# Linear attention, quantised FFN, WKV mixing and routed expert FFN

A Trainium2 kernel in raw Bass, and a series of changes to it. Each change is traced through the code, then its result is given.

Three stages A, B and C (attention, a block-quantised FFN, and WKV time mixing with router logits) run as a software pipeline over tiles of 256 tokens, and `pipeline` gives each compute engine its list of steps with lags 0, 1 and 2. Routing then gives every token row a slot, Pool scatters the rows into `slots_dram`, and the expert FFN runs over `BLOCKS` blocks of 128 slots. In that block loop `sp` loads `xb` in a ring of four, the tensor engine transposes and multiplies with the expert's `w1` and `w2`, the activation engine copies and applies tanh, Vector gates and normalises, and Pool computes the inverse deviation and scatters `yb` to the output. Most block buffers are kept in pairs chosen by block parity. Ordering between engines is by explicit semaphores, and so is most ordering between instructions of one engine, where `Chain` and counters such as `d_dve` and `d_pool` number the instructions to wait for.

## The inputs

The reference program's inputs, by name, type and shape:

~~~text
L0_attn_hidden_states: float32 [1, 2048, 128]
L0_attn_queries_weight: float32 [128, 128]
L0_ffn_w_gate: float32 [352, 128]
L0_ffn_w_up: float32 [352, 128]
L0_ffn_w_down: float32 [128, 352]
L1_attn_time_mix_k: float32 [1, 1, 128]
L1_attn_time_mix_v: float32 [1, 1, 128]
L1_attn_time_mix_r: float32 [1, 1, 128]
L1_attn_time_decay: float32 [128]
L1_attn_time_first: float32 [128]
L1_attn_Wk: float32 [128, 128]
L1_attn_Wv: float32 [128, 128]
L1_attn_Wr: float32 [128, 128]
L1_attn_Wo: float32 [128, 128]
L1_ffn_router_w: float32 [128, 8]
L1_ffn_router_b: float32 [8]
L1_ffn_w1: float32 [8, 128, 1024]
L1_ffn_w2: float32 [8, 512, 128]
~~~

## The kernel

This version passes the check below. Parts that the changes do not touch are left out, as marked.

~~~python
from contextlib import ExitStack
import concourse.bass as bass
from concourse import mybir
F32 = mybir.dt.float32
BF16 = mybir.dt.bfloat16
U32 = mybir.dt.uint32
I32 = mybir.dt.int32
ALU = mybir.AluOpType
ACT = mybir.ActivationFunctionType
AX = mybir.AxisListType
P = 128
D = 128
HEADS, HD = 16, 8
SUB = 2
TT = SUB * P
I_FF = 352
QB = 16
F_CHUNKS = [(0, 128), (128, 128), (256, 96)]
E_N, FFN = 8, 512
FC = FFN // P
EPS = 1e-5
HALF_BITS = 0.5
EXP_MASK = 0x7F800000
ROUND_MAGIC = 1.5 * 2.0 ** 22
TIES_DOWN = 1.0 - 2.0 ** -22
ROW = D + 4
COL_PROB, COL_TOKEN = D, D + 1
class Chain:
    def __init__(self, eng, sem, per_tile):
        self.eng, self.sem, self.per_tile, self.n, self.last = eng, sem, per_tile, 0, None
        self.t = 0
    def tile(self, t):
        assert self.n in (0, self.per_tile), self.n
        self.t, self.n = t, 0
    def did(self, ins, sem=None):
        if sem is None:
            self.n += 1
            ins.then_inc(self.sem, 1)
            self.last = (self.sem, self.t * self.per_tile + self.n)
        else:
            ins.then_inc(sem, 1)
            self.last = (sem, self.t + 1)
    def after(self):
        self.eng.wait_ge(*self.last)
def mk_seq(nc, a):
    x_in, out = a["hidden_states"], a["out"]
    N = x_in.shape[0]
    TILES = N // TT
    COLS = N // P
    BLOCKS = COLS + E_N - 1
    SLOTS = BLOCKS * P
    with ExitStack() as ctx:
        def sb(name, shape, dt=F32):
            return ctx.enter_context(nc.sbuf_tensor(name, shape, dt))
        def sem(name):
            return ctx.enter_context(nc.semaphore(name))
        bank = [ctx.enter_context(nc.psum_tensor(f"bank{i}", [P, 512], F32)) for i in range(8)]
        TZ_LO, TZ_HI, BANK_A, BANK_SUM, BANK_GATE, BANK_UP, BANK_B, BANK_C = bank
        ident = sb("ident", [P, P])
        tri = sb("tri", [P, P])
        tri_strict = sb("tri_strict", [P, P], BF16)
        ones_bf = sb("ones_bf", [P, P], BF16)
        head_mask = sb("head_mask", [P, D])
        minus_half = sb("minus_half", [P, 2])
        eps2 = sb("eps2", [P, 2])
        carrier = sb("carrier", [P, 1])
        wq = sb("wq", [D, D])
        w_raw = sb("w_raw", [P, 6 * D + I_FF])
        w_v = sb("w_v", [P, 6 * D + I_FF])
        w_m = sb("w_m", [P, 6 * D + I_FF])
        NWB = (6 * D + I_FF) // QB
        w_sc = sb("w_sc", [P, 3, NWB])
# ... lines 73 to 159 left out
        blk_cmp = sb("blk_cmp", [1, BLOCKS, E_N])
        blk_e = sb("blk_e", [1, BLOCKS])
        blk_ei = sb("blk_ei", [1, BLOCKS], I32)
        xb = [sb(f"xb{i}", [P, ROW]) for i in range(4)]
        xbT = [sb(f"xbT{i}", [D, P]) for i in range(2)]
        tha = [sb(f"tha{i}", [P, FFN]) for i in range(2)]
        ag = [sb(f"ag{i}", [P, FFN]) for i in range(2)]
        hh = [sb(f"hh{i}", [P, FFN]) for i in range(2)]
        hhT = sb("hhT", [P, FC, P])
        rd = [sb(f"rd{i}", [P, D]) for i in range(2)]
        yb = [sb(f"yb{i}", [P, D]) for i in range(2)]
        tok_u = [sb(f"tok_u{i}", [P, 1], U32) for i in range(2)]
        slots_dram = nc.dram_tensor("slots_dram", [SLOTS, ROW], F32).ap()
        S = {n: sem(n) for n in (
            "w_loaded", "w2_loaded", "x_loaded0", "x_loaded1", "consts", "const_chain", "filler_made", "filler_stored",
            "w_padded", "w_quant_chain", "w_quantised", "w_transposed", "w_ready", "w_folded", "decay_made",
            "a_dve", "a_pool", "xT_mm", "xT_ready", "st_ready", "z0_ready", "z1_ready", "mask_ready", "qq_mm",
# ... lines 177 to 179 left out
            "rb_ready", "mv_b", "rs_b", "x2_ready",
            "c_dve", "c_pool", "c_act", "x2T_mm", "x2T_ready", "kv_mm", "kv_ready", "r_mm", "tr_ready", "pp_ready",
            "arg_out_ready", "arg_st_ready", "e_ready", "in_ready", "frac_ready", "wkv_ready", "y_ready", "o_mm",
            "rc_ready", "mv_c", "rs_c", "x3_ready", "x3T_mm", "x3T_ready", "lg_mm", "bank_c_free",
            "x3_kept0", "x3_kept1",
            "r_dve", "r_act", "r_top", "r_exp", "r_onehot", "rank_mm", "slots_made", "rows_made", "dispatched",
            "d_dve", "d_carrier", "d_pool", "xb_loaded0", "xb_loaded1", "xb_loaded2", "xb_loaded3", "xbT_mm", "xbT_ready",
            "h_mm", "tha_ready", "hh_ready", "hhT_mm", "hhT_ready", "y_mm", "mv_d", "rs_d", "yb_ready", "rd_ready",
            "tok_ready", "stored0", "stored1",
        )}
        x_loaded = [S["x_loaded0"], S["x_loaded1"]]
        x3_kept = [S["x3_kept0"], S["x3_kept1"]]
        xb_loaded = [S[f"xb_loaded{i}"] for i in range(4)]
# ... lines 193 to 201 left out
        block = ctx.enter_context(nc.Block())
        def pipeline(eng, steps, start=lambda stage, t: None):
            lag = {"A": 0, "B": 1, "C": 2}
            def one(t_of, par_of, active):
                for stage in active:
                    start(stage, t_of(stage))
                for stage, step in steps:
                    if stage in active:
                        step(t_of(stage), par_of(stage))
            def peeled(r):
                one(lambda st: r - lag[st], lambda st: (r - lag[st]) % 2,
                    [st for st in "ABC" if 0 <= r - lag[st] < TILES])
            peeled(0)
            peeled(1)
            with eng.Fori(0, TILES // 2 - 1) as i:
                r2 = i * 2 + 2
                for k in range(2):
                    one(lambda st: r2 + (k - lag[st]), lambda st: (k - lag[st]) % 2, "ABC")
            peeled(TILES)
            peeled(TILES + 1)
        @block.sync
        def _(sp):
            x_v = x_in.rearrange("(t s p) d -> t p s d", s=SUB, p=P)
            def load_x(t, par):
                sp.dma_start(xa[par][:, :, :], x_v[t] if isinstance(t, int)
                             else x_v[bass.ds(t, 1)].rearrange("o p s d -> p (o s) d")).then_inc(x_loaded[par], 16)
            load_x(0, 0)
            load_x(1, 1)
# ... lines 230 to 247 left out
            sp.wait_ge(S["filler_made"], 3)
            sp.dma_start(slots_dram.rearrange("(p b) w -> p b w", p=P), filler[:, :].unsqueeze(1).broadcast_to([P, BLOCKS, ROW])).then_inc(S["filler_stored"], 16)
            sp.dma_start(w1[:, :, :], a["w1"].rearrange("e d f -> d e f")).then_inc(S["w2_loaded"], 16)
            sp.dma_start(w2[:, :, :, :], a["w2"].rearrange("e (k p) d -> p e k d", p=P)).then_inc(S["w2_loaded"], 16)
            def next_x(t, par):
                sp.wait_ge(S["ra_ready"], t + 1)
                load_x(t + 2, par)
            def keep_x3(t, par):
                sp.wait_ge(S["x3_ready"], t + 1)
                sp.dma_start(rows[:, bass.ds(t * SUB, SUB), 0:D], x3[par][:, :, :]).then_inc(x3_kept[par], 16)
            next_x(0, 0)
            next_x(1, 1)
# ... lines 260 to 267 left out
            for k in range(2):
                keep_x3(TILES - 2 + k, k)
            def load_block(b, ring):
                sp.dma_start(xb[ring][:, :], slots_dram[bass.ds(b * P, P), :]).then_inc(xb_loaded[ring], 16)
            sp.wait_ge(S["dispatched"], 16 * COLS)
            for b in range(4):
                load_block(b, b)
            with sp.Fori(0, (BLOCKS - 4) // 4) as i:
                b4 = i * 4
                for k in range(4):
                    sp.wait_ge(S["rd_ready"], b4 + k + 1)
                    load_block(b4 + (k + 4), k)
            for b in range((BLOCKS - 4) // 4 * 4, BLOCKS - 4):
                sp.wait_ge(S["rd_ready"], b + 1)
                load_block(b + 4, b % 4)
            for par in range(2):
                sp.wait_ge(stored[par], 16 * ((BLOCKS - par + 1) // 2))
        @block.gpsimd
        def _(gp):
            gp.memset(ident[:, :], 0.0).then_inc(S["const_chain"], 1)
            gp.memset(tri[:, :], 1.0).then_inc(S["const_chain"], 1)
            gp.memset(tri_strict[:, :], 1.0).then_inc(S["const_chain"], 1)
            gp.memset(head_mask[:, :], 1.0).then_inc(S["const_chain"], 1)
            gp.memset(minus_half[:, :], -0.5).then_inc(S["const_chain"], 1)
            gp.memset(eps2[:, :], EPS).then_inc(S["const_chain"], 1)
            gp.wait_ge(S["const_chain"], 6)
            gp.affine_select(out=ident[:, :], in_=ident[:, :], compare_op=ALU.not_equal, fill=1.0, base=0,
                             pattern=[[-1, P]], channel_multiplier=1).then_inc(S["consts"], 1)
            gp.affine_select(out=tri[:, :], in_=tri[:, :], compare_op=ALU.is_ge, fill=0.0, base=0,
                             pattern=[[1, P]], channel_multiplier=-1).then_inc(S["consts"], 1)
            gp.affine_select(out=tri_strict[:, :], in_=tri_strict[:, :], compare_op=ALU.is_ge, fill=0.0, base=-1,
                             pattern=[[1, P]], channel_multiplier=-1).then_inc(S["consts"], 1)
            hm = head_mask[:, :].rearrange("p (h j) -> p h j", j=HD)
            gp.affine_select(out=hm, in_=hm, compare_op=ALU.is_ge, fill=0.0, base=0,
                             pattern=[[-HD, HEADS], [0, HD]], channel_multiplier=1).then_inc(S["const_chain"], 1)
            gp.wait_ge(S["const_chain"], 7)
            gp.affine_select(out=hm, in_=hm, compare_op=ALU.is_ge, fill=0.0, base=HD - 1,
                             pattern=[[HD, HEADS], [0, HD]], channel_multiplier=-1).then_inc(S["consts"], 1)
            gp.wait_ge(S["consts"], 4)
            a_chain = Chain(gp, S["a_pool"], 2)
            b_chain = Chain(gp, S["b_pool"], 4)
            c_chain = Chain(gp, S["c_pool"], 2)
            chains = {"A": a_chain, "B": b_chain, "C": c_chain}
            def rstd(chain, k):
                chain.did(gp.tensor_tensor(ve[k][:, :], mv[k][:, :, 1], eps2[:, :], ALU.add))
                chain.after()
                chain.did(gp.tensor_tensor(rs[k][:, :], ve[k][:, :], minus_half[:, :], ALU.pow), S["rs_" + k])
            def a_outer(t, par):
                gp.wait_ge(x_loaded[par], t * 8 + 8 * (2 - par))
                for s in range(SUB):
                    if not (isinstance(t, int) and t == 0):
                        gp.wait_ge(tz_mm[s], t)
                    xh = xa[par][:, s, :].rearrange("p (h i) -> p h i", i=HD)
                    full = [P, HD, HEADS, HD]
                    left = xh.rearrange("p h i -> p i h").unsqueeze(3).broadcast_to(full)
                    right = xh.unsqueeze(1).broadcast_to(full)
                    ins = gp.tensor_tensor(z[s][:, :, :].rearrange("p i (h j) -> p i h j", j=HD), left, right, ALU.mult)
                    a_chain.did(ins, z_ready[s])
            def a_mask(t, par):
                gp.wait_ge(S["st_ready"], t + 1)
                if not (isinstance(t, int) and t == 0):
                    gp.wait_ge(S["sum_mm"], t)
                a_chain.did(gp.tensor_tensor(masked[0][:, :], state[par][:, :], head_mask[:, :], ALU.mult))
                a_chain.did(gp.tensor_tensor(masked[1][:, :], state_mid[:, :], head_mask[:, :], ALU.mult), S["mask_ready"])
            def a_rstd(t, par):
                gp.wait_ge(S["mv_a"], t + 1)
                rstd(a_chain, "a")
# ... lines 335 to 356 left out
            def b_rstd(t, par):
                gp.wait_ge(S["mv_b"], t + 1)
                rstd(b_chain, "b")
            def c_args(t, par):
                gp.wait_ge(S["pp_ready"], t + 1)
                c_chain.did(gp.tensor_tensor(
                    arg_st[:, :, :], ppkv[par][:, 0:2, 0:TT],
                    ppkv[par][:, 0, 1:TT + 1].unsqueeze(1).broadcast_to([D, 2, TT]), ALU.subtract), S["arg_st_ready"])
            def c_times_v(t, par):
                gp.wait_ge(S["e_ready"], t + 1)
                c_chain.did(gp.tensor_tensor(in_st[:, 0, :], in_st[:, 1, :], ppkv[par][:, 2, 0:TT], ALU.mult))
                c_chain.did(gp.tensor_tensor(in_out[:, 0, :], in_out[:, 1, :], ppkv[par][:, 2, 0:TT], ALU.mult), S["in_ready"])
            def c_wkv(t, par):
                gp.wait_ge(S["frac_ready"], t + 1)
                c_chain.did(gp.tensor_tensor(wkv[:, :], frac[:, 0, :], rden[:, :], ALU.mult), S["wkv_ready"])
            def c_rstd(t, par):
                gp.wait_ge(S["mv_c"], t + 1)
                rstd(c_chain, "c")
            def fill_rows():
                gp.memset(filler[:, :], 0.0).then_inc(S["filler_made"], 1)
                gp.iota(token_f[:, :], pattern=[[P, COLS]], base=0, channel_multiplier=1,
                        allow_small_or_imprecise_dtypes=True).then_inc(S["filler_made"], 1)
                gp.wait_ge(S["filler_made"], 2)
                gp.memset(filler[:, COL_TOKEN:COL_TOKEN + 1], float(2 * N)).then_inc(S["filler_made"], 1)
# ... lines 381 to 384 left out
            ], lambda stage, t: chains[stage].tile(t))
            gp.memset(rows[:, :, COL_TOKEN + 1:ROW], 0.0).then_inc(S["rows_made"], 1)
            gp.tensor_copy(rows[:, :, COL_TOKEN], token_f[:, :]).then_inc(S["rows_made"], 1)
            gp.iota(blk_iota[:, :], pattern=[[1, BLOCKS]], base=0, channel_multiplier=0,
                    allow_small_or_imprecise_dtypes=True).then_inc(S["rows_made"], 1)
            gp.wait_ge(S["rows_made"], 4)
            gp.wait_ge(S["slots_made"], 1)
            for par in range(2):
                gp.wait_ge(x3_kept[par], 16 * (TILES // 2 + 1))
            gp.wait_ge(S["filler_stored"], 16)
            for c in range(COLS):
                gp.indirect_dma_start(
                    out=slots_dram[:, :], out_offset=bass.IndirectOffsetOnAxis(ap=slot_u[:, c:c + 1], axis=0),
                    in_=rows[:, c, :], in_offset=None, bounds_check=SLOTS - 1, oob_is_err=False,
                ).then_inc(S["dispatched"], 16)
            def inverse(b, par):
                gp.wait_ge(S["mv_d"], b + 1)
                gp.tensor_tensor(ve["d"][:, par:par + 1], mv["d"][:, par, 1:2], eps2[:, 0:1], ALU.add).then_inc(S["d_pool"], 1)
                gp.wait_ge(S["d_pool"], b + 1)
                gp.tensor_tensor(rs["d"][:, par:par + 1], ve["d"][:, par:par + 1], minus_half[:, 0:1], ALU.pow).then_inc(S["rs_d"], 1)
            def store(b, par):
                gp.indirect_dma_start(
                    out=out[:, :], out_offset=bass.IndirectOffsetOnAxis(ap=tok_u[par][:, 0:1], axis=0),
                    in_=yb[par][:, :], in_offset=None, bounds_check=N - 1, oob_is_err=False,
                ).then_inc(stored[par], 16)
            inverse(0, 0)
            with gp.Fori(0, BLOCKS // 2) as i:
                b2 = i * 2 + 1
                for k in range(2):
                    gp.wait_ge(S["yb_ready"], b2 + k)
                    inverse(b2 + k, 1 - k)
                    store(b2 + (k - 1), k)
            gp.wait_ge(S["yb_ready"], BLOCKS)
            store(BLOCKS - 1, (BLOCKS - 1) % 2)
        @block.tensor
        def _(pe):
            pe.wait_ge(S["consts"], 4)
            def a_transpose(t, par):
                pe.wait_ge(x_loaded[par], t * 8 + 8 * (2 - par))
                if not (isinstance(t, int) and t == 0):
# ... lines 425 to 431 left out
            def a_project(t, par):
# ... lines 433 to 436 left out
                for s in range(SUB):
                    pe.matmul(BANK_A[:, s * P:(s + 1) * P], xT[:, s * P:(s + 1) * P], wq[:, :], start=True, stop=True)
                pe.matmul(BANK_A[:, TT:2 * TT], wq[:, :], xT[:, :], start=True, stop=True).then_inc(S["qq_mm"], 1)
            def a_prefix(s):
                def step(t, par):
# ... lines 442 to 447 left out
                    pe.matmul(TZ_HI[:, :], tri[:, :], z[s][:, HD // 2:HD, :].rearrange("p i d -> p (i d)"), start=True,
                              stop=True).then_inc(tz_mm[s], 1)
                return step
            def a_sum(s):
                def step(t, par):
# ... lines 453 to 460 left out
                    pe.matmul(o, qq[:, TT + s * P:TT + (s + 1) * P], masked[s][:, :], start=False,
                              stop=True).then_inc(S["sum_mm"] if s else S["sum0_mm"], 1)
                return step
            def b_transpose(t, par):
# ... lines 465 to 470 left out
            def b_gate_up(s):
                def step(t, par):
# ... lines 473 to 479 left out
                    pe.matmul(BANK_GATE[:, 0:I_FF], lhs, w_gu[:, 0, :], start=True, stop=True)
                    pe.matmul(BANK_UP[:, 0:I_FF], lhs, w_gu[:, 1, :], start=True, stop=True).then_inc(gu_mm[s], 1)
                return step
            def b_transpose_h(s):
# ... lines 484 to 500 left out
            def c_transpose(t, par):
                pe.wait_ge(S["x2_ready"], t + 1)
                pe.wait_ge(S["bank_c_free"], t + 1)
                for s in range(SUB):
                    mm = pe.transpose(BANK_C[:, s * P:(s + 1) * P], x2[par][:, s, :], ident[:, :])
                mm.then_inc(S["x2T_mm"], 1)
            def mix(o, w, par):
                pe.matmul(o, w_cur[:, w, :], x2T[par][:, 1:TT + 1], start=True, stop=False)
                return pe.matmul(o, w_prev[:, w, :], x2T[par][:, 0:TT], start=False, stop=True)
            def c_kv(t, par):
                pe.wait_ge(S["x2T_ready"], t + 1)
                mix(BANK_C[:, 0:TT], 0, par)
                mix(BANK_C[:, TT:2 * TT], 1, par).then_inc(S["kv_mm"], 1)
            def c_r(t, par):
                pe.wait_ge(S["kv_ready"], t + 1)
                mix(BANK_C[:, 0:TT], 2, par).then_inc(S["r_mm"], 1)
            def c_out(t, par):
                pe.wait_ge(S["y_ready"], t + 1)
                for s in range(SUB):
                    mm = pe.matmul(BANK_C[:, s * P:(s + 1) * P], yT[:, s * P:(s + 1) * P], wo_half[:, :], start=True, stop=True)
                mm.then_inc(S["o_mm"], 1)
            def c_transpose3(t, par):
                pe.wait_ge(S["x3_ready"], t + 1)
                for s in range(SUB):
                    mm = pe.transpose(BANK_C[:, s * P:(s + 1) * P], x3[par][:, s, :], ident[:, :])
                mm.then_inc(S["x3T_mm"], 1)
            def c_logits(t, par):
                pe.wait_ge(S["x3T_ready"], t + 1)
                for s in range(SUB):
                    mm = pe.matmul(BANK_C[:, s * E_N:(s + 1) * E_N], x3T[:, s * P:(s + 1) * P], router[:, :], start=True, stop=True)
                mm.then_inc(S["lg_mm"], 1)
# ... lines 532 to 549 left out
            for k in range(1, COLS):
                mm = pe.matmul(rank[:, k:COLS, :], ones_bf[:, :], onehot_bf[:, 0:COLS - k, :], start=False, stop=(k == COLS - 1))
            pe.matmul(BANK_B[:, 0:E_N], ones_bf[:, :], count_bf[:, :], start=True, stop=True).then_inc(S["rank_mm"], 1)
            pe.wait_ge(S["slots_made"], 1)
            pe.wait_ge(S["w2_loaded"], 32)
            H_BANKS = [(bank[0], bank[1]), (bank[3], bank[4])]
            BANK_XT, BANK_HT, BANK_Y = bank[5], bank[6], bank[7]
            def up(b, ring, par):
                e = pe.value_load(blk_ei[0:1, bass.ds(b, 1)], min_val=0, max_val=E_N - 1)
                pe.wait_ge(xb_loaded[ring], b * 4 + 4 * (4 - ring))
                if not (isinstance(b, int) and b < 1):
                    pe.wait_ge(S["xbT_ready"], b)
                pe.transpose(BANK_XT[:, 0:P], xb[ring][:, 0:D], ident[:, :]).then_inc(S["xbT_mm"], 1)
                pe.wait_ge(S["xbT_ready"], b + 1)
                if not (isinstance(b, int) and b < 2):
                    pe.wait_ge(S["hh_ready"], b - 1)
                lo, hi = H_BANKS[par]
                w1v = w1[:, :, :].rearrange("p e f -> p (e f)")
                pe.matmul(lo[:, :], xbT[par][:, :], w1v[:, bass.ds(e * (2 * FFN), FFN)], start=True, stop=True)
                pe.matmul(hi[:, :], xbT[par][:, :], w1v[:, bass.ds(e * (2 * FFN) + FFN, FFN)], start=True,
                          stop=True).then_inc(S["h_mm"], 1)
            def down(b, par):
                e = pe.value_load(blk_ei[0:1, bass.ds(b, 1)], min_val=0, max_val=E_N - 1)
                pe.wait_ge(S["hh_ready"], b + 1)
                if not (isinstance(b, int) and b < 1):
                    pe.wait_ge(S["hhT_ready"], b)
                for c in range(FC):
                    mm = pe.transpose(BANK_HT[:, c * P:(c + 1) * P], hh[par][:, c * P:(c + 1) * P], ident[:, :])
                mm.then_inc(S["hhT_mm"], 1)
                pe.wait_ge(S["hhT_ready"], b + 1)
                if not (isinstance(b, int) and b < 1):
                    pe.wait_ge(S["rd_ready"], b)
                w2v = w2[:, :, :, :].rearrange("p e k d -> p (e k d)")
                for c in range(FC):
                    mm = pe.matmul(BANK_Y[:, 0:D], hhT[:, c, :], w2v[:, bass.ds(e * (FC * D) + c * D, D)],
                                   start=(c == 0), stop=(c == FC - 1))
                mm.then_inc(S["y_mm"], 1)
            up(0, 0, 0)
            up(1, 1, 1)
# ... lines 589 to 598 left out
        def _(act):
            b_chain = Chain(act, S["b_act"], 2)
            c_chain = Chain(act, S["c_act"], 5)
            chains = {"B": b_chain, "C": c_chain}
            def a_xT(t, par):
                act.wait_ge(S["xT_mm"], t + 1)
                if not (isinstance(t, int) and t == 0):
                    act.wait_ge(S["qq_mm"], t)
                act.activation(xT[:, :], BANK_A[:, 0:TT], ACT.Copy).then_inc(S["xT_ready"], 1)
            def a_qq(t, par):
                act.wait_ge(S["qq_mm"], t + 1)
                if not (isinstance(t, int) and t == 0):
                    act.wait_ge(S["sum_mm"], t)
                act.activation(qq[:, :], BANK_A[:, :], ACT.Copy).then_inc(S["qq_ready"], 1)
            def b_xqT(t, par):
                act.wait_ge(S["xqT_mm"], t + 1)
                if not (isinstance(t, int) and t == 0):
                    act.wait_ge(gu_mm[1], t)
                act.activation(xqT[:, :], BANK_B[:, 0:TT], ACT.Copy).then_inc(S["xqT_ready"], 1)
            def b_tanh(s):
                def step(t, par):
                    act.wait_ge(gu_mm[s], t + 1)
                    if not (isinstance(t, int) and t == 0):
                        act.wait_ge(h_ready[s], t)
                    act.activation(th[:, s, :], BANK_GATE[:, 0:I_FF], ACT.Tanh, scale=0.5).then_inc(th_ready[s], 1)
                return step
            def b_hT(s):
                def step(t, par):
                    act.wait_ge(hT_mm[s], t + 1)
                    if not (isinstance(t, int) and t == 0):
                        act.wait_ge(S["down_mm"], t)
                    b_chain.did(act.activation(hT[:, s, 0:2, :].rearrange("p c n -> p (c n)"), BANK_B[:, 0:2 * P], ACT.Copy))
                    b_chain.did(act.activation(hT[0:96, s, 2, :], BANK_B[0:96, 2 * P:3 * P], ACT.Copy), hT_ready[s])
                return step
            def c_x2T(t, par):
                act.wait_ge(S["x2T_mm"], t + 1)
                c_chain.did(act.activation(x2T[par][:, 0:1], x2T[1 - par][:, TT:TT + 1], ACT.Copy))
                c_chain.did(act.activation(x2T[par][:, 1:TT + 1], BANK_C[:, 0:TT], ACT.Copy), S["x2T_ready"])
            def c_kv(t, par):
                act.wait_ge(S["kv_mm"], t + 1)
                c_chain.did(act.activation(ppkv[par][:, 1:3, 0:TT], BANK_C[:, :].rearrange("p (w n) -> p w n", w=2),
                                           ACT.Copy), S["kv_ready"])
            def c_r(t, par):
                act.wait_ge(S["r_mm"], t + 1)
                c_chain.did(act.activation(tr[:, :], BANK_C[:, 0:TT], ACT.Tanh, scale=0.5), S["tr_ready"])
            def c_exp(t, par):
                act.wait_ge(S["arg_out_ready"], t + 1)
                act.wait_ge(S["arg_st_ready"], t + 1)
# ... lines 647 to 649 left out
                c_chain.did(act.activation(in_st[:, 1, :], arg_st[:, 1, :], ACT.Exp), S["e_ready"])
            def c_x3T(t, par):
                act.wait_ge(S["x3T_mm"], t + 1)
                c_chain.did(act.activation(x3T[:, :], BANK_C[:, 0:TT], ACT.Copy), S["x3T_ready"])
            def c_lg(t, par):
                act.wait_ge(S["lg_mm"], t + 1)
                c_chain.did(act.activation(logits[:, bass.ds(t * SUB, SUB), :].rearrange("p c e -> p (c e)"),
                                           BANK_C[:, 0:SUB * E_N], ACT.Copy))
                c_chain.did(act.activation(zero8[:, 0:1], zero8[:, 1:2], ACT.Copy), S["bank_c_free"])
# ... lines 659 to 663 left out
            act.wait_ge(S["w_transposed"], 1)
            for g in range(2):
                act.activation(w_gu[:, g, :], [BANK_GATE, BANK_UP][g][:, 0:I_FF], ACT.Copy).then_inc(S["w_ready"], 1)
            act.activation(w_dn[:, 0:2, :].rearrange("p c n -> p (c n)"), BANK_B[:, 0:2 * P], ACT.Copy, scale=0.5).then_inc(S["w_ready"], 1)
            act.activation(w_dn[0:96, 2, :], BANK_B[0:96, 2 * P:3 * P], ACT.Copy, scale=0.5).then_inc(S["w_ready"], 1)
            pipeline(act, [
                ("A", a_xT), ("C", c_x2T), ("A", a_qq), ("C", c_kv), ("B", b_xqT), ("C", c_r), ("B", b_tanh(0)),
                ("C", c_exp), ("B", b_tanh(1)), ("B", b_hT(0)), ("B", b_hT(1)), ("C", c_x3T), ("C", c_lg),
            ], lambda stage, t: chains[stage].tile(t) if stage in chains else None)
            act.wait_ge(S["r_top"], 1)
            act.activation(el[:, :, :], eq[:, :, :], ACT.Exp).then_inc(S["r_exp"], 1)
            H_BANKS = [(bank[0], bank[1]), (bank[3], bank[4])]
            def up(b, par):
                act.wait_ge(S["xbT_mm"], b + 1)
                if not (isinstance(b, int) and b < 2):
                    act.wait_ge(S["h_mm"], b - 1)
                act.activation(xbT[par][:, :], bank[5][:, 0:P], ACT.Copy).then_inc(S["xbT_ready"], 1)
                act.wait_ge(S["h_mm"], b + 1)
                if not (isinstance(b, int) and b < 2):
                    act.wait_ge(S["hh_ready"], b - 1)
                act.activation(tha[par][:, :], H_BANKS[par][0][:, :], ACT.Tanh, scale=0.5).then_inc(S["tha_ready"], 1)
            def down(b):
                act.wait_ge(S["hhT_mm"], b + 1)
                if not (isinstance(b, int) and b < 1):
                    act.wait_ge(S["y_mm"], b)
                act.activation(hhT[:, :, :].rearrange("p c n -> p (c n)"), bank[6][:, :], ACT.Copy).then_inc(S["hhT_ready"], 1)
            up(0, 0)
            up(1, 1)
# ... lines 692 to 694 left out
            with act.Fori(0, (BLOCKS - 3) // 4) as i:
                b4 = i * 4 + 3
                for k in range(4):
                    up(b4 + k, (3 + k) % 2)
                    down(b4 + (k - 1))
            down(BLOCKS - 1)
        @block.vector
        def _(ve_):
            v = ve_
            a_chain = Chain(v, S["a_dve"], 8)
            b_chain = Chain(v, S["b_dve"], 18)
            c_chain = Chain(v, S["c_dve"], 13)
            chains = {"A": a_chain, "B": b_chain, "C": c_chain}
            def quantise(chain, src, n, sc, vv, mm, floor, last_sem=None):
                nb = n // QB
                chain.did(v.tensor_reduce(sc[:, 0, :], src.rearrange("p (b e) -> p b e", e=QB), AX.X, ALU.max,
                                          apply_absolute_value=True))
                chain.after()
                chain.did(v.tensor_scalar(sc[:, 1, :], sc[:, 0, :], 1.0 / 6.0, floor, ALU.mult, ALU.max))
                chain.after()
                chain.did(v.reciprocal(sc[:, 2, :], sc[:, 1, :]))
                chain.after()
                chain.did(v.scalar_tensor_tensor(
                    out=vv.rearrange("p (b e) -> p b e", e=QB), in0=src.rearrange("p (b e) -> p b e", e=QB),
                    scalar=TIES_DOWN, in1=sc[:, 2, :].unsqueeze(2).broadcast_to([P, nb, QB]), op0=ALU.mult, op1=ALU.mult))
                chain.after()
                chain.did(v.tensor_scalar(mm.bitcast(U32), vv.bitcast(U32), EXP_MASK, None, ALU.bitwise_and))
                chain.after()
                chain.did(v.tensor_scalar(mm, mm, 1.0, ROUND_MAGIC, ALU.max, ALU.mult), last_sem)
            def norm_stats(chain, k, src):
                for s in range(SUB):
                    chain.did(v.bn_stats(stats[k][:, s, :], src[:, s, :]))
                chain.after()
                chain.did(v.memset(carrier[:, :], 0.0))
                for s in range(SUB):
                    chain.did(v.bn_aggr(mv[k][:, s, :], stats[k][:, s, :]), None if s == 0 else S["mv_" + k])
            def norm_apply(chain, k, t, src, dst, done):
                v.wait_ge(S["rs_" + k], t + 1)
                for s in range(SUB):
                    chain.did(v.tensor_scalar(dst[:, s, :], src[:, s, :], mv[k][:, s, 0:1], rs[k][:, s:s + 1],
                                              ALU.subtract, ALU.mult), None if s == 0 else done)
# ... lines 736 to 759 left out
            def a_norm(t, par):
                v.wait_ge(S["sum_mm"], t + 1)
                a_chain.did(v.tensor_tensor(ra[:, :, :], BANK_SUM[:, 0:TT].rearrange("p (s d) -> p s d", s=SUB),
                                            xa[par][:, :, :], ALU.add), S["ra_ready"])
                a_chain.after()
                norm_stats(a_chain, "a", ra)
            def a_out(t, par):
                norm_apply(a_chain, "a", t, ra, x1[par], S["x1_ready"])
            def b_quant_x(t, par):
                v.wait_ge(S["x1_ready"], t + 1)
                if not (isinstance(t, int) and t == 0):
                    v.wait_ge(S["xq_ready"], t)
                quantise(b_chain, x1[par][:, :, :].rearrange("p s d -> p (s d)"), TT, sc1, qv1[:, :], qm1[:, :], 1e-12, S["qx"])
            def b_gate(s):
                def step(t, par):
                    v.wait_ge(th_ready[s], t + 1)
                    b_chain.did(v.scalar_tensor_tensor(out=ug[:, s, :], in0=th[:, s, :], scalar=1.0,
                                                       in1=BANK_GATE[:, 0:I_FF], op0=ALU.add, op1=ALU.mult))
                    b_chain.after()
                    b_chain.did(v.tensor_tensor(h2[:, s, :], ug[:, s, :], BANK_UP[:, 0:I_FF], ALU.mult), h_ready[s])
                return step
# ... lines 781 to 787 left out
            def b_norm(t, par):
                v.wait_ge(S["down_mm"], t + 1)
                b_chain.did(v.tensor_tensor(rb[:, :, :], BANK_B[:, 0:TT].rearrange("p (s d) -> p s d", s=SUB),
                                            x1[par][:, :, :], ALU.add), S["rb_ready"])
                b_chain.after()
                norm_stats(b_chain, "b", rb)
            def b_out(t, par):
                norm_apply(b_chain, "b", t, rb, x2[par], S["x2_ready"])
# ... lines 796 to 821 left out
            def c_y(t, par):
                v.wait_ge(S["wkv_ready"], t + 1)
                v.wait_ge(S["tr_ready"], t + 1)
                c_chain.did(v.scalar_tensor_tensor(out=yT[:, :], in0=tr[:, :], scalar=1.0, in1=wkv[:, :],
                                                   op0=ALU.add, op1=ALU.mult), S["y_ready"])
            def c_norm(t, par):
                v.wait_ge(S["o_mm"], t + 1)
                c_chain.did(v.tensor_tensor(rc[:, :, :], BANK_C[:, 0:TT].rearrange("p (s d) -> p s d", s=SUB),
                                            x2[par][:, :, :], ALU.add))
                c_chain.after()
                norm_stats(c_chain, "c", rc)
            def c_out(t, par):
                v.wait_ge(x3_kept[par], t * 8 + 8 * (2 - par))
                norm_apply(c_chain, "c", t, rc, x3[par], S["x3_ready"])
# ... lines 836 to 847 left out
            w_chain.tile(0)
            NW = 6 * D + I_FF
# ... lines 850 to 855 left out
            w_chain.did(v.tensor_tensor(
                w_raw[:, :].rearrange("p (b e) -> p b e", e=QB), w_v[:, :].rearrange("p (b e) -> p b e", e=QB),
                w_sc[:, 1, :].unsqueeze(2).broadcast_to([P, NWB, QB]), ALU.mult), S["w_quantised"])
            v.tensor_scalar(anti_mixes[:, :], mixes[:, :], -1.0, 1.0, ALU.mult, ALU.add).then_inc(S["w_padded"], 1)
            v.wait_ge(S["w_padded"], 9)
            for w in range(3):
                v.tensor_scalar(w_cur[:, w, :], w_kvr[:, w, :], mixes[:, w:w + 1], None, ALU.mult).then_inc(S["w_folded"], 1)
                last = v.tensor_scalar(w_prev[:, w, :], w_kvr[:, w, :], anti_mixes[:, w:w + 1], None, ALU.mult)
                last.then_inc(S["w_folded"], 1)
            v.wait_ge(S["decay_made"], 2)
            v.tensor_scalar(w_decay_row[:, :], w_decay_row[:, :], w_decay[:, 0:1], None, ALU.add).then_inc(S["w_padded"], 1)
            v.wait_ge(S["w_padded"], 10)
            pipeline(v, [
# ... lines 869 to 871 left out
            ], lambda stage, t: chains[stage].tile(t))
            r = Chain(v, S["r_dve"], 17)
            r.tile(0)
            CE = [P, COLS, E_N]
# ... lines 876 to 900 left out
            r.after()
            v.tensor_scalar(rows[:, :, COL_PROB], sume[:, :], 0.5, None, ALU.mult).then_inc(S["rows_made"], 1)
            v.wait_ge(S["rank_mm"], 1)
            BIG = 1.5 * 2.0 ** 23
# ... lines 905 to 918 left out
            r.after()
            v.tensor_reduce(slot_f[:, :], slot3[:, :, :], AX.X, ALU.add).then_inc(S["d_dve"], 1)
            v.wait_ge(S["rows_made"], 4)
            v.tensor_tensor(blk_cmp[:, :, :], blk_iota[:, :].unsqueeze(2).broadcast_to([1, BLOCKS, E_N]),
                            blk_end[0:1, :].unsqueeze(1).broadcast_to([1, BLOCKS, E_N]), ALU.is_ge).then_inc(S["d_dve"], 1)
            v.wait_ge(S["d_dve"], 2)
            v.tensor_copy(slot_u[:, :], slot_f[:, :]).then_inc(S["d_dve"], 1)
            v.tensor_reduce(blk_e[:, :], blk_cmp[:, :, :], AX.X, ALU.add).then_inc(S["d_dve"], 1)
            v.wait_ge(S["d_dve"], 4)
            v.tensor_scalar(blk_ei[:, :], blk_e[:, :], float(E_N - 1), None, ALU.min).then_inc(S["slots_made"], 1)
            H_BANKS = [(bank[0], bank[1]), (bank[3], bank[4])]
            DB, DN = 4, 3
            def gate(b, par, earlier=True):
                v.wait_ge(S["tha_ready"], b + 1)
                v.scalar_tensor_tensor(out=ag[par][:, :], in0=tha[par][:, :], scalar=1.0, in1=H_BANKS[par][0][:, :],
                                       op0=ALU.add, op1=ALU.mult).then_inc(S["d_dve"], 1)
                if earlier:
                    finish_out(b - 2, par)
                v.wait_ge(S["d_dve"], b * DN + (DB + 1 - (0 if isinstance(b, int) and b == 0 else 2)))
                if earlier:
                    v.wait_ge(S["hhT_mm"], b - 1)
                v.tensor_tensor(hh[par][:, :], ag[par][:, :], H_BANKS[par][1][:, :], ALU.mult).then_inc(S["hh_ready"], 1)
            def finish_stats(b, ring, last=0):
                par = ring % 2
                v.wait_ge(S["y_mm"], b + 1)
                if not (isinstance(b, int) and b < 2):
                    v.wait_ge(S["yb_ready"], b - 1)
                v.scalar_tensor_tensor(out=rd[par][:, :], in0=bank[7][:, 0:D], scalar=xb[ring][:, COL_PROB:COL_PROB + 1],
                                       in1=xb[ring][:, 0:D], op0=ALU.mult, op1=ALU.add).then_inc(S["d_dve"], 1)
                if not (isinstance(b, int) and b < 2):
                    v.wait_ge(stored[par], (b - par) * 8)
                v.tensor_copy(tok_u[par][:, :], xb[ring][:, COL_TOKEN:COL_TOKEN + 1]).then_inc(S["rd_ready"], 1)
                n_dve = b * DN + (DB + 3 - last)
                v.wait_ge(S["d_dve"], n_dve)
                v.bn_stats(stats["d"][:, par, :], rd[par][:, :]).then_inc(S["d_dve"], 1)
                v.wait_ge(S["d_dve"], n_dve + 1)
                v.memset(carrier[:, :], 0.0).then_inc(S["d_carrier"], 1)
                v.bn_aggr(mv["d"][:, par, :], stats["d"][:, par, :]).then_inc(S["mv_d"], 1)
            def finish_out(b, par):
                v.wait_ge(S["rs_d"], b + 1)
                v.tensor_scalar(yb[par][:, :], rd[par][:, :], mv["d"][:, par, 0:1], rs["d"][:, par:par + 1], ALU.subtract,
                                ALU.mult).then_inc(S["yb_ready"], 1)
            gate(0, 0, earlier=False)
            gate(1, 1, earlier=False)
            finish_stats(0, 0)
            gate(2, 0)
            finish_stats(1, 1)
            with v.Fori(0, (BLOCKS - 3) // 4) as i:
                b4 = i * 4 + 3
                for k in range(4):
                    gate(b4 + k, (3 + k) % 2)
                    finish_stats(b4 + (k - 1), (2 + k) % 4)
            finish_out(BLOCKS - 2, (BLOCKS - 2) % 2)
            finish_stats(BLOCKS - 1, (BLOCKS - 1) % 4, last=1)
            finish_out(BLOCKS - 1, (BLOCKS - 1) % 2)
N_W_LOADS = 15
def kernel(**inputs):
    import numpy as np
    import concourse.bacc as bacc
    from concourse.bass_utils import run_bass_kernel_spmd
    given = {k: np.asarray(v) for k, v in inputs.items()}
    x = given["L0_attn_hidden_states"]
    laid = {
        "hidden_states": x.reshape(x.shape[1], x.shape[2]),
        "wq": given["L0_attn_queries_weight"],
        "w_gate": given["L0_ffn_w_gate"], "w_up": given["L0_ffn_w_up"], "w_down": given["L0_ffn_w_down"],
        "mixes": np.stack([given["L1_attn_time_mix_" + n].reshape(-1) for n in "kvr"], axis=1),
        "wk_t": given["L1_attn_Wk"].T, "wv_t": given["L1_attn_Wv"].T, "wr_t": given["L1_attn_Wr"].T,
        "wo_t": given["L1_attn_Wo"].T,
        "decay": given["L1_attn_time_decay"].reshape(-1, 1), "first": given["L1_attn_time_first"].reshape(-1, 1),
        "router": given["L1_ffn_router_w"], "router_b": given["L1_ffn_router_b"],
        "w1": given["L1_ffn_w1"], "w2": given["L1_ffn_w2"],
    }
    nc = bacc.Bacc("TRN2", target_bir_lowering=False, num_devices=1)
    arrays, handles = {}, {}
    for name, array in laid.items():
        arrays["in_" + name] = np.ascontiguousarray(array)
        handles[name] = nc.dram_tensor("in_" + name, arrays["in_" + name].shape, F32, kind="ExternalInput").ap()
    out_shape = laid["hidden_states"].shape
    handles["out"] = nc.dram_tensor("out_dram", out_shape, F32, kind="ExternalOutput").ap()
    mk_seq(nc, handles)
    r = run_bass_kernel_spmd(nc, [arrays], core_ids=[0])
    return r.results[0]["out_dram"].reshape(x.shape)
~~~

## The check

Each version is built for the chip and then run in the instruction-level simulator with its race detector on. The run must end, and the outputs must be finite and agree with the reference within bounds. A version can fail by a data race (a PSUM bank conflict among them), a semaphore race, a deadlock, NaN or inf, wrong values, a read of memory that it has not written, or a refusal by the build. The simulator fills memory that was never written with NaN and refuses most reads of bytes that still belong to an earlier tile.

## Change 1, to the kernel above

~~~diff
--- before.py
+++ after.py
@@ -399,10 +399,11 @@
                 ).then_inc(S["dispatched"], 16)
             def inverse(b, par):
                 gp.wait_ge(S["mv_d"], b + 1)
-                gp.tensor_tensor(ve["d"][:, par:par + 1], mv["d"][:, par, 1:2], eps2[:, 0:1], ALU.add).then_inc(S["d_pool"], 1)
+                gp.tensor_scalar(ve["d"][:, par:par + 1], mv["d"][:, par, 1:2], EPS, None, ALU.add).then_inc(S["d_pool"], 1)
                 gp.wait_ge(S["d_pool"], b + 1)
                 gp.tensor_tensor(rs["d"][:, par:par + 1], ve["d"][:, par:par + 1], minus_half[:, 0:1], ALU.pow).then_inc(S["rs_d"], 1)
             def store(b, par):
+                gp.wait_ge(S["yb_ready"], b + 1)
                 gp.indirect_dma_start(
                     out=out[:, :], out_offset=bass.IndirectOffsetOnAxis(ap=tok_u[par][:, 0:1], axis=0),
                     in_=yb[par][:, :], in_offset=None, bounds_check=N - 1, oob_is_err=False,
~~~

In `inverse`, Pool now adds `EPS` as an immediate through `tensor_scalar` instead of reading `eps2`, and `store` gains a wait on `yb_ready` for its own block. Two things are to be checked: whether `ve["d"]` still receives the variance plus `EPS` before the `pow` reads it, and whether Vector can raise `yb_ready` to `b + 1` without needing anything that Pool issues after that wait.

`mv["d"][:, par, 1:2]` is the variance that `bn_aggr` writes as it raises `mv_d` to `b + 1`, and `eps2` was a tensor filled by `gp.memset(eps2[:, :], EPS)`. The immediate `EPS` is the same addend on the same `[P, 1]` input and output. The new instruction still carries `.then_inc(S["d_pool"], 1)`, one per block, and `gp.wait_ge(S["d_pool"], b + 1)` still stands ahead of the `pow`. The sum is complete before it is read.

`yb_ready` only rises, by one per `finish_out`. In the loop `gp.wait_ge(S["yb_ready"], b2 + k)` precedes `store(b2 + (k - 1), k)`, whose new wait asks for `b2 + (k - 1) + 1`, the same number. Before the last store Pool already waits for `BLOCKS`, again the same number. Each new wait therefore finds its threshold passed.

The older waits close no circle either. `finish_out(b)` needs `rs_d` at `b + 1` from `inverse(b)`, and `finish_stats(b)` needs `stored` for block `b - 2`. Pool issues both earlier than its wait for `b + 1`.

Verdict: it passes the check.

Result: the version passed the check.

## Change 2, on top of change 1

~~~diff
--- before.py
+++ after.py
@@ -62,8 +62,6 @@
         ones_bf = sb("ones_bf", [P, P], BF16)
         head_mask = sb("head_mask", [P, D])
         minus_half = sb("minus_half", [P, 2])
-        eps2 = sb("eps2", [P, 2])
-        carrier = sb("carrier", [P, 1])
         wq = sb("wq", [D, D])
         w_raw = sb("w_raw", [P, 6 * D + I_FF])
         w_v = sb("w_v", [P, 6 * D + I_FF])
@@ -183,7 +181,7 @@
             "rc_ready", "mv_c", "rs_c", "x3_ready", "x3T_mm", "x3T_ready", "lg_mm", "bank_c_free",
             "x3_kept0", "x3_kept1",
             "r_dve", "r_act", "r_top", "r_exp", "r_onehot", "rank_mm", "slots_made", "rows_made", "dispatched",
-            "d_dve", "d_carrier", "d_pool", "xb_loaded0", "xb_loaded1", "xb_loaded2", "xb_loaded3", "xbT_mm", "xbT_ready",
+            "d_dve", "d_pool", "xb_loaded0", "xb_loaded1", "xb_loaded2", "xb_loaded3", "xbT_mm", "xbT_ready",
             "h_mm", "tha_ready", "hh_ready", "hhT_mm", "hhT_ready", "y_mm", "mv_d", "rs_d", "yb_ready", "rd_ready",
             "tok_ready", "stored0", "stored1",
         )}
@@ -289,8 +287,7 @@
             gp.memset(tri_strict[:, :], 1.0).then_inc(S["const_chain"], 1)
             gp.memset(head_mask[:, :], 1.0).then_inc(S["const_chain"], 1)
             gp.memset(minus_half[:, :], -0.5).then_inc(S["const_chain"], 1)
-            gp.memset(eps2[:, :], EPS).then_inc(S["const_chain"], 1)
-            gp.wait_ge(S["const_chain"], 6)
+            gp.wait_ge(S["const_chain"], 5)
             gp.affine_select(out=ident[:, :], in_=ident[:, :], compare_op=ALU.not_equal, fill=1.0, base=0,
                              pattern=[[-1, P]], channel_multiplier=1).then_inc(S["consts"], 1)
             gp.affine_select(out=tri[:, :], in_=tri[:, :], compare_op=ALU.is_ge, fill=0.0, base=0,
@@ -300,7 +297,7 @@
             hm = head_mask[:, :].rearrange("p (h j) -> p h j", j=HD)
             gp.affine_select(out=hm, in_=hm, compare_op=ALU.is_ge, fill=0.0, base=0,
                              pattern=[[-HD, HEADS], [0, HD]], channel_multiplier=1).then_inc(S["const_chain"], 1)
-            gp.wait_ge(S["const_chain"], 7)
+            gp.wait_ge(S["const_chain"], 6)
             gp.affine_select(out=hm, in_=hm, compare_op=ALU.is_ge, fill=0.0, base=HD - 1,
                              pattern=[[HD, HEADS], [0, HD]], channel_multiplier=-1).then_inc(S["consts"], 1)
             gp.wait_ge(S["consts"], 4)
@@ -309,7 +306,7 @@
             c_chain = Chain(gp, S["c_pool"], 2)
             chains = {"A": a_chain, "B": b_chain, "C": c_chain}
             def rstd(chain, k):
-                chain.did(gp.tensor_tensor(ve[k][:, :], mv[k][:, :, 1], eps2[:, :], ALU.add))
+                chain.did(gp.tensor_scalar(ve[k][:, :], mv[k][:, :, 1], EPS, None, ALU.add))
                 chain.after()
                 chain.did(gp.tensor_tensor(rs[k][:, :], ve[k][:, :], minus_half[:, :], ALU.pow), S["rs_" + k])
             def a_outer(t, par):
@@ -409,14 +406,12 @@
                     in_=yb[par][:, :], in_offset=None, bounds_check=N - 1, oob_is_err=False,
                 ).then_inc(stored[par], 16)
             inverse(0, 0)
+            store(0, 0)
             with gp.Fori(0, BLOCKS // 2) as i:
                 b2 = i * 2 + 1
                 for k in range(2):
-                    gp.wait_ge(S["yb_ready"], b2 + k)
                     inverse(b2 + k, 1 - k)
-                    store(b2 + (k - 1), k)
-            gp.wait_ge(S["yb_ready"], BLOCKS)
-            store(BLOCKS - 1, (BLOCKS - 1) % 2)
+                    store(b2 + k, 1 - k)
         @block.tensor
         def _(pe):
             pe.wait_ge(S["consts"], 4)
@@ -556,7 +551,6 @@
             H_BANKS = [(bank[0], bank[1]), (bank[3], bank[4])]
             BANK_XT, BANK_HT, BANK_Y = bank[5], bank[6], bank[7]
             def up(b, ring, par):
-                e = pe.value_load(blk_ei[0:1, bass.ds(b, 1)], min_val=0, max_val=E_N - 1)
                 pe.wait_ge(xb_loaded[ring], b * 4 + 4 * (4 - ring))
                 if not (isinstance(b, int) and b < 1):
                     pe.wait_ge(S["xbT_ready"], b)
@@ -564,13 +558,13 @@
                 pe.wait_ge(S["xbT_ready"], b + 1)
                 if not (isinstance(b, int) and b < 2):
                     pe.wait_ge(S["hh_ready"], b - 1)
+                e = pe.value_load(blk_ei[0:1, bass.ds(b, 1)], min_val=0, max_val=E_N - 1)
                 lo, hi = H_BANKS[par]
                 w1v = w1[:, :, :].rearrange("p e f -> p (e f)")
                 pe.matmul(lo[:, :], xbT[par][:, :], w1v[:, bass.ds(e * (2 * FFN), FFN)], start=True, stop=True)
                 pe.matmul(hi[:, :], xbT[par][:, :], w1v[:, bass.ds(e * (2 * FFN) + FFN, FFN)], start=True,
                           stop=True).then_inc(S["h_mm"], 1)
             def down(b, par):
-                e = pe.value_load(blk_ei[0:1, bass.ds(b, 1)], min_val=0, max_val=E_N - 1)
                 pe.wait_ge(S["hh_ready"], b + 1)
                 if not (isinstance(b, int) and b < 1):
                     pe.wait_ge(S["hhT_ready"], b)
@@ -580,6 +574,7 @@
                 pe.wait_ge(S["hhT_ready"], b + 1)
                 if not (isinstance(b, int) and b < 1):
                     pe.wait_ge(S["rd_ready"], b)
+                e = pe.value_load(blk_ei[0:1, bass.ds(b, 1)], min_val=0, max_val=E_N - 1)
                 w2v = w2[:, :, :, :].rearrange("p e k d -> p (e k d)")
                 for c in range(FC):
                     mm = pe.matmul(BANK_Y[:, 0:D], hhT[:, c, :], w2v[:, bass.ds(e * (FC * D) + c * D, D)],
@@ -702,9 +697,9 @@
         @block.vector
         def _(ve_):
             v = ve_
-            a_chain = Chain(v, S["a_dve"], 8)
-            b_chain = Chain(v, S["b_dve"], 18)
-            c_chain = Chain(v, S["c_dve"], 13)
+            a_chain = Chain(v, S["a_dve"], 7)
+            b_chain = Chain(v, S["b_dve"], 17)
+            c_chain = Chain(v, S["c_dve"], 12)
             chains = {"A": a_chain, "B": b_chain, "C": c_chain}
             def quantise(chain, src, n, sc, vv, mm, floor, last_sem=None):
                 nb = n // QB
@@ -726,7 +721,6 @@
                 for s in range(SUB):
                     chain.did(v.bn_stats(stats[k][:, s, :], src[:, s, :]))
                 chain.after()
-                chain.did(v.memset(carrier[:, :], 0.0))
                 for s in range(SUB):
                     chain.did(v.bn_aggr(mv[k][:, s, :], stats[k][:, s, :]), None if s == 0 else S["mv_" + k])
             def norm_apply(chain, k, t, src, dst, done):
@@ -953,7 +947,6 @@
                 v.wait_ge(S["d_dve"], n_dve)
                 v.bn_stats(stats["d"][:, par, :], rd[par][:, :]).then_inc(S["d_dve"], 1)
                 v.wait_ge(S["d_dve"], n_dve + 1)
-                v.memset(carrier[:, :], 0.0).then_inc(S["d_carrier"], 1)
                 v.bn_aggr(mv["d"][:, par, :], stats["d"][:, par, :]).then_inc(S["mv_d"], 1)
             def finish_out(b, par):
                 v.wait_ge(S["rs_d"], b + 1)
~~~

The change drops `eps2` and `carrier` with their instructions and adjusts the counts, moves `value_load` later in `up` and `down`, and issues `store(b)` directly after `inverse(b)`. Two things are to be checked: whether each `Chain`'s `per_tile` equals the counted instructions of one tile, and whether `finish_out(b)` can raise `yb_ready` to `b + 1` while Pool waits in `store(b)`.

`did` counts an instruction only when `sem` is `None`, and behind a counted one `after` waits for `self.t * self.per_tile + self.n`. `norm_stats` is called once per tile by each of `a_norm`, `b_norm` and `c_norm`; it counted two `bn_stats`, the `memset` and the first `bn_aggr`, and now counts three. So 8, 18 and 13 become 7, 17 and 12. `chain.after()` still separates `bn_stats` from `bn_aggr`. In `rstd` one counted add replaces another, and `const_chain` gets five memsets and one select against waits for 5 and 6. `blk_ei` is covered by the wait on `slots_made` before `up(0, 0, 0)`, wherever `value_load` stands.

Pool now runs `inverse(0)`, `store(0)`, `inverse(1)`, `store(1)`. While it waits in `store(b)` for `yb_ready` at `b + 1`, `rs_d` is already to reach `b + 1` through `inverse(b)`. Vector passed `finish_stats(b)` to raise `mv_d`, and its wait on `stored` there asks for block `b - 2`, issued earlier: `finish_stats(2)` needs 16 from `store(0)`. `finish_out(b)` follows in `gate(b + 2)`, or after the loop for the last two blocks, and frees Pool. The wait for `tha_ready` ahead of it in `gate` hangs on `up` of the tensor and activation engines, whose waits name no semaphore that Pool raises, and on loads that `sp` issues behind `rd_ready` of blocks Vector has already passed.

Verdict: it passes the check.

Result: the version passed the check.

## Change 3, to the kernel above

~~~diff
--- before.py
+++ after.py
@@ -368,7 +368,7 @@
                 c_chain.did(gp.tensor_tensor(in_out[:, 0, :], in_out[:, 1, :], ppkv[par][:, 2, 0:TT], ALU.mult), S["in_ready"])
             def c_wkv(t, par):
                 gp.wait_ge(S["frac_ready"], t + 1)
-                c_chain.did(gp.tensor_tensor(wkv[:, :], frac[:, 0, :], rden[:, :], ALU.mult), S["wkv_ready"])
+                c_chain.did(gp.tensor_tensor(wkv[:, :], frac[:, 0, :], rden[:, :], ALU.pow), S["wkv_ready"])
             def c_rstd(t, par):
                 gp.wait_ge(S["mv_c"], t + 1)
                 rstd(c_chain, "c")
~~~

In `c_wkv`, the Pool instruction that combines `frac[:, 0, :]` and `rden` into `wkv` uses `ALU.pow` in place of `ALU.mult`. Two things are to be checked: whether `wkv` holds the weighted average that `c_y` and the reference expect, and whether the result is finite for every sign and size that `frac[:, 0, :]` and `rden` can take.

`c_times_v` multiplies row 1 of `in_st` and `in_out` by `ppkv[par][:, 2, 0:TT]` into row 0, so row 0 carries weight times v and row 1 the weight. The lines that build `frac` and `rden` are left out; by their names and use, `frac[:, 0, :]` is the numerator built on row 0 and `rden` the reciprocal of the denominator, and their product is the weighted average of v, which `c_y` scales by `tr` plus 1 into `yT`. With `pow` the numerator is raised to the power `rden`: a numerator of 9 over a denominator of 2 gives 3 where 4.5 is due. `wkv` no longer holds the average.

v comes from `mix(BANK_C[:, TT:2 * TT], 1, par)`, a projection of `x2`, from which `norm_apply` has subtracted the mean, and `ACT.Copy` leaves its sign alone. Its values fall on both sides of zero. The weights are exponentials and positive, so the numerator is negative wherever the average of v is, while `rden` is positive and in general no integer. A negative base under a fractional exponent has no real value, so `wkv` receives NaN there. This is met ahead of any comparison of the merely wrong values.

Verdict: it produces NaN or inf.

Result: the version produced NaN or inf.

~~~text
NonfiniteError: wkv has 15342 nan elements, 46.820068359375%
~~~

## Change 4, on top of change 2

~~~diff
--- before.py
+++ after.py
@@ -161,10 +161,10 @@
         xb = [sb(f"xb{i}", [P, ROW]) for i in range(4)]
         xbT = [sb(f"xbT{i}", [D, P]) for i in range(2)]
         tha = [sb(f"tha{i}", [P, FFN]) for i in range(2)]
-        ag = [sb(f"ag{i}", [P, FFN]) for i in range(2)]
+        ag = sb("ag", [P, FFN])
         hh = [sb(f"hh{i}", [P, FFN]) for i in range(2)]
         hhT = sb("hhT", [P, FC, P])
-        rd = [sb(f"rd{i}", [P, D]) for i in range(2)]
+        rd = sb("rd", [P, D])
         yb = [sb(f"yb{i}", [P, D]) for i in range(2)]
         tok_u = [sb(f"tok_u{i}", [P, 1], U32) for i in range(2)]
         slots_dram = nc.dram_tensor("slots_dram", [SLOTS, ROW], F32).ap()
@@ -394,24 +394,21 @@
                     out=slots_dram[:, :], out_offset=bass.IndirectOffsetOnAxis(ap=slot_u[:, c:c + 1], axis=0),
                     in_=rows[:, c, :], in_offset=None, bounds_check=SLOTS - 1, oob_is_err=False,
                 ).then_inc(S["dispatched"], 16)
-            def inverse(b, par):
+            def finish(b, par):
                 gp.wait_ge(S["mv_d"], b + 1)
-                gp.tensor_scalar(ve["d"][:, par:par + 1], mv["d"][:, par, 1:2], EPS, None, ALU.add).then_inc(S["d_pool"], 1)
+                gp.tensor_scalar(ve["d"][:, 0:1], mv["d"][:, 0, 1:2], EPS, None, ALU.add).then_inc(S["d_pool"], 1)
                 gp.wait_ge(S["d_pool"], b + 1)
-                gp.tensor_tensor(rs["d"][:, par:par + 1], ve["d"][:, par:par + 1], minus_half[:, 0:1], ALU.pow).then_inc(S["rs_d"], 1)
-            def store(b, par):
+                gp.tensor_tensor(rs["d"][:, 0:1], ve["d"][:, 0:1], minus_half[:, 0:1], ALU.pow).then_inc(S["rs_d"], 1)
                 gp.wait_ge(S["yb_ready"], b + 1)
                 gp.indirect_dma_start(
                     out=out[:, :], out_offset=bass.IndirectOffsetOnAxis(ap=tok_u[par][:, 0:1], axis=0),
                     in_=yb[par][:, :], in_offset=None, bounds_check=N - 1, oob_is_err=False,
                 ).then_inc(stored[par], 16)
-            inverse(0, 0)
-            store(0, 0)
             with gp.Fori(0, BLOCKS // 2) as i:
-                b2 = i * 2 + 1
+                b2 = i * 2
                 for k in range(2):
-                    inverse(b2 + k, 1 - k)
-                    store(b2 + k, 1 - k)
+                    finish(b2 + k, k)
+            finish(BLOCKS - 1, (BLOCKS - 1) % 2)
         @block.tensor
         def _(pe):
             pe.wait_ge(S["consts"], 4)
@@ -923,48 +920,47 @@
             v.tensor_scalar(blk_ei[:, :], blk_e[:, :], float(E_N - 1), None, ALU.min).then_inc(S["slots_made"], 1)
             H_BANKS = [(bank[0], bank[1]), (bank[3], bank[4])]
             DB, DN = 4, 3
-            def gate(b, par, earlier=True):
+            def gate(b, par):
                 v.wait_ge(S["tha_ready"], b + 1)
-                v.scalar_tensor_tensor(out=ag[par][:, :], in0=tha[par][:, :], scalar=1.0, in1=H_BANKS[par][0][:, :],
+                v.scalar_tensor_tensor(out=ag[:, :], in0=tha[par][:, :], scalar=1.0, in1=H_BANKS[par][0][:, :],
                                        op0=ALU.add, op1=ALU.mult).then_inc(S["d_dve"], 1)
-                if earlier:
-                    finish_out(b - 2, par)
                 v.wait_ge(S["d_dve"], b * DN + (DB + 1 - (0 if isinstance(b, int) and b == 0 else 2)))
-                if earlier:
+                if not (isinstance(b, int) and b < 2):
                     v.wait_ge(S["hhT_mm"], b - 1)
-                v.tensor_tensor(hh[par][:, :], ag[par][:, :], H_BANKS[par][1][:, :], ALU.mult).then_inc(S["hh_ready"], 1)
-            def finish_stats(b, ring, last=0):
+                v.tensor_tensor(hh[par][:, :], ag[:, :], H_BANKS[par][1][:, :], ALU.mult).then_inc(S["hh_ready"], 1)
+            def finish_stats(b, ring):
+                v.wait_ge(S["y_mm"], b + 1)
+                v.scalar_tensor_tensor(out=rd[:, :], in0=bank[7][:, 0:D], scalar=xb[ring][:, COL_PROB:COL_PROB + 1],
+                                       in1=xb[ring][:, 0:D], op0=ALU.mult, op1=ALU.add).then_inc(S["d_dve"], 1)
                 par = ring % 2
-                v.wait_ge(S["y_mm"], b + 1)
-                if not (isinstance(b, int) and b < 2):
-                    v.wait_ge(S["yb_ready"], b - 1)
-                v.scalar_tensor_tensor(out=rd[par][:, :], in0=bank[7][:, 0:D], scalar=xb[ring][:, COL_PROB:COL_PROB + 1],
-                                       in1=xb[ring][:, 0:D], op0=ALU.mult, op1=ALU.add).then_inc(S["d_dve"], 1)
                 if not (isinstance(b, int) and b < 2):
                     v.wait_ge(stored[par], (b - par) * 8)
                 v.tensor_copy(tok_u[par][:, :], xb[ring][:, COL_TOKEN:COL_TOKEN + 1]).then_inc(S["rd_ready"], 1)
-                n_dve = b * DN + (DB + 3 - last)
+            def finish_norm(b, par, n_dve):
                 v.wait_ge(S["d_dve"], n_dve)
-                v.bn_stats(stats["d"][:, par, :], rd[par][:, :]).then_inc(S["d_dve"], 1)
+                v.bn_stats(stats["d"][:, 0, :], rd[:, :]).then_inc(S["d_dve"], 1)
                 v.wait_ge(S["d_dve"], n_dve + 1)
-                v.bn_aggr(mv["d"][:, par, :], stats["d"][:, par, :]).then_inc(S["mv_d"], 1)
+                v.bn_aggr(mv["d"][:, 0, :], stats["d"][:, 0, :]).then_inc(S["mv_d"], 1)
             def finish_out(b, par):
                 v.wait_ge(S["rs_d"], b + 1)
-                v.tensor_scalar(yb[par][:, :], rd[par][:, :], mv["d"][:, par, 0:1], rs["d"][:, par:par + 1], ALU.subtract,
+                v.tensor_scalar(yb[par][:, :], rd[:, :], mv["d"][:, 0, 0:1], rs["d"][:, 0:1], ALU.subtract,
                                 ALU.mult).then_inc(S["yb_ready"], 1)
-            gate(0, 0, earlier=False)
-            gate(1, 1, earlier=False)
-            finish_stats(0, 0)
+            def finish(b, ring, last=0):
+                par = ring % 2
+                finish_stats(b, ring)
+                finish_norm(b, par, b * DN + (DB + 3 - last))
+                finish_out(b, par)
+            gate(0, 0)
+            gate(1, 1)
+            finish(0, 0)
             gate(2, 0)
-            finish_stats(1, 1)
+            finish(1, 1)
             with v.Fori(0, (BLOCKS - 3) // 4) as i:
                 b4 = i * 4 + 3
                 for k in range(4):
                     gate(b4 + k, (3 + k) % 2)
-                    finish_stats(b4 + (k - 1), (2 + k) % 4)
-            finish_out(BLOCKS - 2, (BLOCKS - 2) % 2)
-            finish_stats(BLOCKS - 1, (BLOCKS - 1) % 4, last=1)
-            finish_out(BLOCKS - 1, (BLOCKS - 1) % 2)
+                    finish(b4 + (k - 1), (2 + k) % 4)
+            finish(BLOCKS - 1, (BLOCKS - 1) % 4, last=1)
 N_W_LOADS = 15
 def kernel(**inputs):
     import numpy as np
~~~

The change reduces `ag` and `rd` to one buffer each, uses column 0 of the block statistics, and finishes each block with one `finish` call on Vector and on Pool. Two things are to be checked: whether `gate(b)`'s read of `ag` is ordered before the next `gate` writes it, and whether `finish_out(b)`'s read of `rd` is ordered before `finish_stats(b + 1)` writes it.

`gate(0, 0)` and `gate(1, 1)` stand back to back. In the first, `v.tensor_tensor(hh[par][:, :], ag[:, :], ...)` reads `ag` and raises `hh_ready` to 1; in the second, `scalar_tensor_tensor` overwrites `ag` after one wait, `tha_ready` at 2. The activation engine raises that in `up(1, 1)` after `xbT_mm` and `h_mm` reach 2; its `hh_ready` wait, like the one in the tensor engine's `up`, is skipped for `b < 2`. Vector's own last wait, `d_dve` at 5, covers the write of `ag` in `gate(0, 0)` and not the read behind it. No semaphore orders that read before the new write: a race on `ag`. The Trainium skill's VectorE page reports stale data for a read behind a write and none for this order, so the rule broken is the race detector's.

`rd` has a second such pair. After the loop's last call, `finish(BLOCKS - 2)`, comes `finish(BLOCKS - 1, ...)` directly, and its write of `rd` waits only for `y_mm`, which no `yb_ready` gates. `gate(1, 1)` precedes every `finish`, so `ag` is met first.

Verdict: it fails with a data race.

Result: the version failed with a data race.

~~~text
RaceCondition: Single-core race (core 0)
WRITE(ag) without proper synchronization with prior op READ(ag) which is DVE instruction #501, but this WRITE is only synchronized with DVE instructions through #500.
Prior Instruction I-2428 : DVE TensorTensor wait:S[d_dve]>=5 out=[dt.float32@hh0_set:[[512, 128], [1, 512]]] in=[dt.float32@ag_set:[[512, 128], [1, 512]], dt.float32@bank1_set:[[512, 128], [1, 512]]] op=AluOpType.mult  update:S[hh_ready]++1
[cut]
~~~
